# A change to a kernel

A Trainium2 kernel in raw Bass. Each change is traced through the code before it is run; then its result is given, and at the end why.

## The inputs

The reference program's inputs, by name, type and shape:

~~~text
x: float32 [128, 512]
src: int32 [2176]
dst: int32 [2176]
L0_gnn_W: float32 [8, 512, 64]
L0_gnn_a: float32 [8, 128, 1]
L0_ffn_r_w1: float32 [512, 128]
L0_ffn_r_b1: float32 [128]
L0_ffn_r_w2: float32 [128, 3]
L0_ffn_r_b2: float32 [3]
L0_ffn_wq0: float32 [512, 512]
L0_ffn_wk0: float32 [512, 512]
L0_ffn_wv0: float32 [512, 512]
L0_ffn_wo0: float32 [512, 512]
L0_ffn_wq1: float32 [512, 512]
L0_ffn_wk1: float32 [512, 256]
L0_ffn_wv1: float32 [512, 256]
L0_ffn_wo1: float32 [512, 512]
L0_ffn_wq2: float32 [512, 512]
L0_ffn_wk2: float32 [512, 64]
L0_ffn_wv2: float32 [512, 64]
L0_ffn_wo2: float32 [512, 512]
L1_gnn_norm1_g: float32 [512]
L1_gnn_norm1_b: float32 [512]
L1_gnn_norm2_g: float32 [512]
L1_gnn_norm2_b: float32 [512]
L1_gnn_W_conv: float32 [512, 512]
L1_gnn_b_conv: float32 [512]
L1_gnn_Wq: float32 [512, 512]
L1_gnn_Wk: float32 [512, 512]
L1_gnn_Wv: float32 [512, 512]
L1_gnn_Wo: float32 [512, 512]
L1_gnn_proj: float32 [256, 64]
L1_ffn_w_q: float32 [512, 512]
L1_ffn_keys: float32 [8, 256, 2, 32]
L1_ffn_weight_down_embed: float32 [2048, 512]
L1_ffn_weight_up_embed: float32 [2048, 512]
L2_gnn_virt_h: float32 [1, 512]
L2_gnn_virt_edge_index: int32 [2, 1]
L2_gnn_Wq: float32 [512, 512]
L2_gnn_Wk: float32 [512, 512]
L2_gnn_Wv: float32 [512, 512]
L2_gnn_bn_gamma: float32 [512]
L2_gnn_bn_beta: float32 [512]
L2_ffn_gate_Wk: float32 [512, 512]
L2_ffn_gate_bk: float32 [512]
L2_ffn_expert_queries: float32 [8, 512]
L2_ffn_Wqkv: float32 [8, 1536, 512]
L2_ffn_bqkv: float32 [8, 1536]
L2_ffn_Wo: float32 [8, 512, 512]
L2_ffn_bo: float32 [8, 512]
L2_ffn_g1: float32 [8, 512]
L2_ffn_be1: float32 [8, 512]
L2_ffn_W1: float32 [8, 64, 512]
L2_ffn_bf1: float32 [8, 64]
L2_ffn_W2: float32 [8, 512, 64]
L2_ffn_bf2: float32 [8, 512]
L2_ffn_g2: float32 [8, 512]
L2_ffn_be2: float32 [8, 512]
L3_gnn_W1: float32 [512, 512]
L3_gnn_b1: float32 [512]
L3_gnn_W2: float32 [512, 512]
L3_gnn_b2: float32 [512]
L3_gnn_W3: float32 [512, 512]
L3_gnn_b3: float32 [512]
L3_ffn_router_w: float32 [512, 8]
L3_ffn_router_b: float32 [8]
L3_ffn_Wi: float32 [8, 512, 2048]
L3_ffn_Wh: float32 [8, 512, 2048]
L3_ffn_b: float32 [8, 2048]
L3_ffn_Wo: float32 [8, 512, 512]
L3_ffn_bo: float32 [8, 512]
~~~

## The kernel

This version passes the check below. Parts that the changes do not touch are left out, as marked.

~~~python
from contextlib import ExitStack
import concourse.bass as bass
from concourse import mybir
F32 = mybir.dt.float32
BF16 = mybir.dt.bfloat16
I32 = mybir.dt.int32
U32 = mybir.dt.uint32
ALU = mybir.AluOpType
ACT = mybir.ActivationFunctionType
AX = mybir.AxisListType
P = 128
D = 512
CH = D // P
H = 8
DH = D // H
# ... lines 16 to 25 left out
E = 8
# ... lines 27 to 42 left out
STEPS = {
# ... lines 44 to 73 left out
    "exph_vector_steps": [("exph_k_ready", 1), ("exph_clipped", 2), ("exph_weights_ready", 2), ("exph_h_ready", 1),
                          ("gate_max_ready", 1), ("gated_ready", 1), ("gated_t_ready", 1)],
    "exph_scalar_steps": [("exph_q_ready", 1), ("exph_exp_ready", 2), ("exph_v_ready", 1),
                          ("gate_exp_ready", 1), ("router_exp_ready", 1)],
    "router_tensor_steps": [("router_scored", 1), ("router_counted", 1), ("lstm_gated_transposed", 1),
# ... lines 79 to 85 stand in the diff
LSTM_SLOTS = (((0, 1, 2, 3),), ((4, 5, 6, 7),), ((8, 10, 12, 0), (9, 11, 13, 1)), ((2, 4, 5, 6),),
              ((3, 9, 11, 13), (8, 10, 12, 7)), ((2, 4, 5, 0),))
# ... lines 88 to 93 stand in the diff
    return sum(slot in slots for step in LSTM_SLOTS[:n + 1] for slots in step)
STEP_BASE = {}
for _semaphore, _steps in STEPS.items():
    _n = 0
# ... lines 98 to 100 left out
def build(nc, A, out):
    ctx = ExitStack()
    signals = {}
    def sig(name):
        name = STEP_BASE.get(name, (name, 0))[0]
        if name not in signals:
            signals[name] = ctx.enter_context(nc.semaphore(name))
        return signals[name]
    def at(name, value):
        return sig(name), STEP_BASE.get(name, (name, 0))[1] + value
    with ctx:
# ... lines 112 to 118 left out
        erows = sb("erows", [P, 2, 5, D])
        r_w1 = erows[:, 1, 0, :].rearrange("p (c n) -> p c n", c=CH)
# ... lines 121 to 123 left out
        attn_a = erows[:, 1, 1, 0:CH * F2].rearrange("p (c n) -> p c n", c=CH)
# ... lines 125 to 138 left out
        ident = sb("ident", [P, P])
# ... lines 140 to 165 left out
        prob = prob_store[:, 0:H * P].rearrange("p (h n) -> p h n", h=H)
        prob_t = sb("prob_t", [P, H, P])
# ... lines 168 to 227 left out
        def l3_w(n, j):
            return [l3_rows(slots[j]).rearrange("p (c n) -> p c n", c=CH) for slots in LSTM_SLOTS[n]]
# ... lines 230 to 245 left out
        peer_all, peer_exp, peer_rest, peer_pick = (
            tile.rearrange("p (b n) -> p b n", b=4) for tile in (
                big[:, 0:4 * PICKS], big[:, 4 * PICKS:8 * PICKS], prob_t[:].rearrange("p h n -> p (h n)"),
                prob_store[:, 0:4 * PICKS]))
        h_t = (ctx_t, x1_t)
# ... lines 251 to 253 left out
        base8, keys8, top8, sp8, picked8, halfgate = (v[:, P + 8 * k:P + 8 * k + 8] for k in range(6))
        base_of = v[:, 2 * P:2 * P + 64].rearrange("p (e r) -> p e r", e=E)
        oh0, oh1, mask8, slot2 = (v[:, 3 * P + 8 * k:3 * P + 8 * k + 8] for k in range(4))
        gathered_t = {2: z_t[:], 3: qk_t[:, 0:CH, :], 4: z_t[:]}
# ... lines 258 to 263 stand in the diff
            return ps[:, b, :].rearrange("p (h d) -> p h d", h=H)
        def ctx_half(copy, a):
            r = slice(DH * a, DH * a + DH)
            pt = ps[r, a, 0:CH * PERF_N].rearrange("p (c n) -> p c n", c=CH)
            copy(x1_t[r, :, 0:PERF_N], pt)
            return copy(x1_t[r, :, PERF_N:P], pt[:, :, PERF_N - 1:PERF_N].broadcast_to([DH, CH, P - PERF_N]))
# ... lines 270 to 273 left out
        def _(sp):
            def load_dense(name):
# ... lines 276 to 280 left out
                if name == "peer_tables":
                    sp.dma_start(peer_down, A["peer_down"][:, :, 0:PICKS]).then_inc(s, 16)
                    sp.dma_start(peer_up, A["peer_up"][0:PICKS, :].rearrange("(c p) n -> p c n", p=P)).then_inc(s, 16)
                elif name == "l0_W":
                    sp.dma_start(slot(name)[:, 0:CH * D // 2], A[name][:, 0:CH * D // 2]) \
                        .then_inc(sig("gat_w_first_landed"), 16)
                    sp.dma_start(slot(name)[:, CH * D // 2:], A[name][:, CH * D // 2:]).then_inc(s, 16)
                else:
                    sp.dma_start(slot(name), A[name].rearrange("p c n -> p (c n)")).then_inc(s, 16)
            def load_l2(e, u):
                sp.dma_start(l2_wqk(u), A["l2_wqk"][e]).then_inc(sig(f"l2_wqk_landed{u}"), 16)
                sp.dma_start(l2_wv(u), A["l2_wv"][e]).then_inc(sig(f"l2_wv_landed{u}"), 16)
                sp.dma_start(wo_of(u), A["l2_wo"][e]).then_inc(sig(f"l2_wo_landed{u}"), 16)
                sp.dma_start(ew1[:, u], A["l2_w1"][e]).then_inc(sig(f"l2_small_landed{u}"), 16)
                sp.dma_start(ew2[:, u], A["l2_w2"][e]).then_inc(sig(f"l2_small_landed{u}"), 16)
            def load_l2_rows(e, u):
                sp.dma_start(erows[:, u], A["l2_rows"][e].rearrange("(a r) n -> a r n", a=1)
# ... lines 298 to 306 stand in the diff
            for name in DENSE[1:SLOTS]:
                load_dense(name)
            for tile, name in ((r_w1[:], "r_w1"), (r_w2[:], "r_w2"), (r_b1[:], "r_b1")):
                sp.dma_start(tile, A[name]).then_inc(sig("router_landed"), 16)
            sp.dma_start(r_b2[:], A["r_b2"]).then_inc(sig("router_landed"), 16)
            for n in range(3):
                sp.dma_start(gqa_wq_all[:, n, :], A["gqa_wq"][n]).then_inc(sig("gqa_wq_landed"), 16)
            sp.dma_start(cols[:], A["cols"]).then_inc(sig("params_landed"), 16)
            sp.dma_start(proj_t[0:DH], A["proj_t"]).then_inc(sig("params_landed"), 16)
            sp.dma_start(proj_t[DH:P], A["proj_t"]).then_inc(sig("params_landed"), 16)
            for tile, name in ((keys_t[:], "keys_t"), (bqk[:], "bqk"), (bf1[:], "bf1"), (eq_t[:], "eq_t"),
                               (be2[:], "be2"), (router_w[:], "router_w"), (lstm_b[:], "lstm_b"),
                               (lstm_bo[:], "lstm_bo")):
                sp.dma_start(tile, A[name][0] if name == "keys_t" else A[name]).then_inc(sig("late_params_landed"), 16)
            sp.dma_start(gcn_b3[:], A["gcn_b3"].broadcast_to([P, D])).then_inc(sig("late_params_landed"), 16)
            sp.dma_start(router_b[:], A["router_b"].broadcast_to([P, E])).then_inc(sig("late_params_landed"), 16)
            sp.wait_ge(*at("edges_counted", 1))
            for n in range(3):
                sp.dma_start(gqa_wk_all[:, n, :], A["gqa_wk"][n]).then_inc(sig("gqa_wk_landed"), 16)
# ... lines 326 to 328 left out
            for tile, name in ((gqa_wv, "wv"), (gqa_wo, "wo")):
                sp.dma_start(tile.rearrange("p c n -> p (c n)"), A[f"gqa_{name}"][variant]) \
# ... lines 331 to 339 left out
            def reload_wqk(n):
                sp.wait_ge(*at("l2_qk_projected", n * 2 - 2))
                sp.dma_start(l2_wqk(n % 2), A["l2_wqk"][n]).then_inc(sig(f"l2_wqk_landed{n % 2}"), 16)
            def reload_wv(n):
                sp.wait_ge(*at("l2_v_projected", n - 1))
                sp.dma_start(l2_wv(n % 2), A["l2_wv"][n]).then_inc(sig(f"l2_wv_landed{n % 2}"), 16)
# ... lines 346 to 348 left out
            for n in range(2, E):
                u = n % 2
                sp.wait_ge(*at("l2_o_projected", n * 2 - 2))
                sp.dma_start(wo_of(u), A["l2_wo"][n]).then_inc(sig(f"l2_wo_landed{u}"), 16)
# ... lines 353 to 355 left out
                sp.dma_start(ew1[:, u], A["l2_w1"][n]).then_inc(sig(f"l2_small_landed{u}"), 16)
                sp.dma_start(ew2[:, u], A["l2_w2"][n]).then_inc(sig(f"l2_small_landed{u}"), 16)
                if n + 1 < E:
                    reload_wv(n + 1)
                sp.wait_ge(*at("l2_expert_added", n - 1))
                load_l2_rows(n, u)
            sp.wait_ge(*at("l2_qk_projected", 2 * (E - 1)))
            sp.wait_ge(*at("l2_v_projected", E - 1))
# ... lines 364 to 376 stand in the diff
            load_lstm(r1, 0, 4)
            load_lstm(r1, 1, 5)
            load_lstm(r1, 2, 6)
            load_lstm(r1, 3, 7)
# ... lines 381 to 388 stand in the diff
            load_lstm(r5, 2, 13)
            sp.wait_ge(*at("l3_gates_projected", 1))
            load_lstm(r4, 3, 0)
            sp.wait_ge(*at("l3_gates_projected", 2))
            load_lstm(r5, 3, 1)
# ... lines 394 to 400 stand in the diff
            load_lstm(r3, 2, 5)
            sp.wait_ge(*at("l3_gates_projected", 6))
            load_lstm(r3, 3, 6)
            r6, r7 = (expert_of_rank(r) for r in LSTM_RANKS[4])
            sp.wait_ge(*at("l3_o_projected", 1))
            load_lstm(r6, 0, 3)
            sp.wait_ge(*at("l3_gates_projected", 7))
            load_lstm(r7, 0, 8)
            load_lstm(r6, 1, 9)
            sp.wait_ge(*at("l3_gates_projected", 8))
            load_lstm(r7, 1, 10)
            load_lstm(r6, 2, 11)
# ... lines 413 to 421 stand in the diff
            sp.wait_ge(*at("l3_gates_projected", 10))
            load_lstm(r2, 0, 2)
            sp.wait_ge(*at("l3_gates_projected", 11))
            load_lstm(r2, 1, 4)
            sp.wait_ge(*at("l3_gates_projected", 12))
# ... lines 427 to 435 left out
        def _(pool):
            pool.memset(ident[:], 0.0).then_inc(sig("pool_cleared"), 1)
# ... lines 438 to 442 left out
            pool.affine_select(out=ident[:], in_=ident[:], compare_op=ALU.not_equal, fill=1.0, base=0,
# ... lines 444 to 466 left out
            def pair_sums(k):
                for h in (2 * k, 2 * k + 1):
# ... lines 469 to 472 left out
                    pool.tensor_tensor(peer_all[:, h % 4, :].rearrange("p (i j) -> p i j", i=TOPK),
                                       topv[:, h % 4, :].unsqueeze(2).broadcast_to([P, TOPK, TOPK]),
                                       topif[:, h % 4, :].unsqueeze(1).broadcast_to([P, TOPK, TOPK]), ALU.add) \
                        .then_inc(sig("peer_sum_ready"), 1)
            def diagonal(k):
# ... lines 478 to 480 left out
                pool.tensor_scalar(x1_t[:, 0, :], ident[:], pickinv[:, 2 * k:2 * k + 1], None, ALU.mult) \
# ... lines 482 to 490 left out
            def residual_rows(n, rows_value, u):
                pool.wait_ge(*at(f"l2_rows_landed{u}", rows_value))
                pool.tensor_tensor(erows[:, u, BO, :], erows[:, u, BO, :], y[:], ALU.add) \
                    .then_inc(sig("l2_residual_ready"), 1)
            def inner_norms(n, first):
                pool.wait_ge(*at("l2_var_ready", n * 2 + first))
# ... lines 497 to 512 left out
            pool.wait_ge(*at("x_updated", 6))
            for k in range(3):
                pool.tensor_scalar(slots3[:, k * P:(k + 1) * P], iota_f[:], float(k * P), None, ALU.add) \
                    .then_inc(sig("lstm_tables_ready"), 1)
            pool.affine_select(out=upper, in_=ones[:], compare_op=ALU.is_gt, fill=0.0, base=0,
# ... lines 518 to 523 stand in the diff
            for tile, name in ((src_i[:], "src"), (dst_i[:], "dst")):
                act.dma_start(tile, A[name]).then_inc(sig("edges_landed"), 16)
            act.preload_act_table(ACT.Exp)
            def layer_norm_t(k):
                for half in range(2):
# ... lines 529 to 532 left out
            def exps(scores_max, done, n, scale, halves=range(2)):
                for a in halves:
                    act.wait_ge(*at(scores_max, n * 2 + (a + 1)))
                    for g in range(4):
                        s = 4 * a + g
                        last = nc.scalar.activation(prob[:, s, :], ps[:, 3 + a, g * P:(g + 1) * P], ACT.Exp,
                                                    bias=nmax_s[:, s:s + 1], scale=scale, accum_out=rsum[:, s:s + 1])
# ... lines 540 to 545 left out
            for h in range(H):
                if h % 4 == 0:
                    act.wait_ge(*at("gat_max_ready", h // 4 + 1))
                nc.scalar.activation(prob[:, h, :], prob[:, h, :], ACT.Exp, bias=nmax[:, h:h + 1],
                                     accum_out=rsum[:, h:h + 1]).then_inc(sig("gat_prob_ready"), 1)
            act.wait_ge(*at("gat_prob_transposed", 2))
            nc.scalar.copy(prob_t[:, 4:8, :].rearrange("p h n -> p (h n)"), bank(6)).then_inc(sig("gat_prob_t_ready1"), 1)
# ... lines 553 to 567 left out
            nc.scalar.copy(qk_t[:, 0:CH, :].rearrange("p c n -> p (c n)"), bank(0)).then_inc(sig("gqa_q_ready"), 1)
            exps("gqa_max_ready", "gqa_exps_ready", 0, DH ** -0.5)
            act.wait_ge(*at("gqa_prob_transposed", 2))
            nc.scalar.copy(prob_t[:, 4:8, :].rearrange("p h n -> p (h n)"), bank(7)).then_inc(sig("gqa_prob_t_ready1"), 1)
            act.wait_ge(*at("gqa_attended", 1))
            nc.scalar.copy(ctx_t[:].rearrange("p c n -> p (c n)"), bank(4)).then_inc(sig("gqa_ctx_t_ready"), 1)
# ... lines 574 to 576 left out
            for a in range(2):
                r = slice(DH * a, DH * a + DH)
# ... lines 579 to 589 left out
            nc.scalar.copy(ctxv[:], bank(3)).then_inc(sig("conv_h_ready"), 1)
# ... lines 591 to 594 left out
            nc.scalar.copy(prob_t[:, 4:8, :].rearrange("p h n -> p (h n)"), bank(5)).then_inc(sig("perf_q_t_ready1"), 1)
# ... lines 596 to 611 left out
            def diagonal(k):
# ... lines 613 to 615 left out
                nc.scalar.mul(x1_t[:, 1, :], ident[:], pickinv[:, 2 * k + 1:2 * k + 2]).then_inc(sig("peer_diag_ready1"), 1)
# ... lines 617 to 633 left out
            nc.scalar.copy(qk_t[:, 0:CH, :].rearrange("p c n -> p (c n)"), bank(0)).then_inc(sig("exph_q_ready"), 1)
            for a in range(2):
                act.wait_ge(*at("exph_clipped", a + 1))
                nc.scalar.activation(prob[:, 4 * a:4 * a + 4, :], prob[:, 4 * a:4 * a + 4, :], ACT.Exp,
                                     scale=DH ** -0.5).then_inc(sig("exph_exp_ready"), 1)
# ... lines 639 to 647 left out
            def prob_t_copy(n):
                act.wait_ge(*at("l2_prob_transposed", n * 2 + 2))
                nc.scalar.copy(prob_t[:, 4:8, :].rearrange("p h n -> p (h n)"), bank(6)).then_inc(sig("l2_prob_t_ready1"), 1)
            def expert_act(n, b, has_next, has_second):
                act.wait_ge(*at("l2_attended", n + 1))
                nc.scalar.copy(ctx_t[:].rearrange("p c n -> p (c n)"), bank(b)).then_inc(sig("l2_ctx_t_ready"), 1)
# ... lines 654 to 659 left out
                nc.scalar.copy(x1_t[:].rearrange("p c n -> p (c n)"), bank(7)).then_inc(sig("l2_x1_t_ready"), 1)
# ... lines 661 to 666 left out
                nc.scalar.activation(h2[:], bank(7), ACT.Gelu).then_inc(sig("l2_h2_ready"), 1)
# ... lines 668 to 673 left out
            nc.scalar.activation(gate8[:], gate8[:], ACT.Exp, bias=small[:, 0:1], scale=D ** -0.5,
# ... lines 675 to 695 left out
            gate_tiles = (prob[:, 0:4, :], prob[:, 4:8, :], prob_t[:, 0:4, :])
            def dense_gate(n, j, e):
                bias, scale, first = ((lstm_hb, 0.5, 0), (lstm_b, 1.0, 8), (lstm_hb, 0.5, 12))[j]
                act.wait_ge(*at("l3_gates_projected", n * 3 + (j + 1)))
                if j == 2 and n:
                    act.wait_ge(*at("l3_h_ready", n))
                for c in range(CH):
                    last = nc.scalar.activation(gate_tiles[j][:, c, :], ps[:, j, c * P:(c + 1) * P], ACT.Tanh,
# ... lines 704 to 712 stand in the diff
                    .then_inc(sig("l3_cell_tanh_ready"), 1)
            def gathered_copy(n):
                act.wait_ge(*at("l3_gathered", routed_before(n) + 1))
                nc.scalar.copy(gathered_t[n].rearrange("p c n -> p (c n)"), bank(5)).then_inc(sig("l3_gathered_t_ready"), 1)
            def routed_h_copy(n):
                act.wait_ge(*at("l3_h_transposed", routed_before(n) + 1))
                nc.scalar.copy(h_t[n % 2][:].rearrange("p c n -> p (c n)"), bank(6)).then_inc(sig("l3_h_t_ready"), 1)
# ... lines 720 to 725 left out
            first = expert_of_rank(LSTM_RANKS[1][0])
            second = expert_of_rank(LSTM_RANKS[5][0])
            for j in range(3):
                dense_gate(1, j, first)
# ... lines 730 to 752 left out
        def _(pe):
            def weights(name):
                pe.wait_ge(*at(f"dense_landed{DENSE.index(name) % SLOTS}", landed[name]))
            def keep_clock(b, times=8):
                for _ in range(times):
                    pe.matmul(ps[:, b, 3 * P:4 * P], ident[:], ident[:], start=True, stop=True)
            def layer_norm_transpose(k):
                for half in range(2):
                    pe.wait_ge(*at("y_ready", 2 * k + half + 1))
                    for c in range(2):
                        f = (2 * half + c) * P
                        last = pe.transpose(ps[:, 7 - half, c * P:(c + 1) * P], y[:, f:f + P], ident[:])
                    last.then_inc(sig("y_transposed"), 1)
            def project_term(b, in_t, w, c):
                return pe.matmul(bank(b), in_t[:, c, :], w[:, c, :], start=(c == 0), stop=(c == CH - 1))
            def project(b, in_t, w):
                for c in range(CH):
                    last = project_term(b, in_t, w, c)
                return last
            def project_t(b, in_t, w, chunks=CH, first=0, n=P):
                for m in range(chunks):
                    for c in range(CH):
                        last = pe.matmul(ps[:, b, m * n:(m + 1) * n], w[:, c, (first + m) * P:(first + m + 1) * P],
                                         in_t[:, c, 0:n], start=(c == 0), stop=(c == CH - 1))
                return last
            def scores(done):
                for g in range(4):
                    for a in range(2):
                        r = slice(DH * a, DH * a + DH)
# ... lines 782 to 785 left out
            def transpose_half(ready, done, n, a, b):
                pe.wait_ge(*at(ready, n * 2 + (a + 1)))
                for g in range(4):
                    last = pe.transpose(ps[:, b, g * P:(g + 1) * P], prob[:, 4 * a + g, :], ident[:])
                last.then_inc(sig(done), 1)
            def attend(b, ready0, ready1, n):
                for a in range(2):
                    pe.wait_ge(*at((ready0, ready1)[a], n + 1))
                for g in range(4):
                    for a in range(2):
                        h = 2 * g + a
                        last = pe.matmul(ps[DH * a:DH * a + DH, b, g * P:(g + 1) * P], v[:, h * DH:(h + 1) * DH],
                                         prob_t[:, 4 * a + g, :], start=True, stop=True)
                return last
            def residual_first(banks, updated):
                pe.wait_ge(*at("x_updated", updated))
                for half, b in enumerate(banks):
                    pe.matmul(ps[:, b, 0:D // 2], ident[:], x[:, half * D // 2:(half + 1) * D // 2], start=True, stop=False)
            def residual_project(banks, in_t, w, chunks):
                for half, b in enumerate(banks):
                    for c in range(chunks):
                        last = pe.matmul(ps[:, b, 0:D // 2], in_t[:, c, :], w[:, c, half * D // 2:(half + 1) * D // 2],
                                         start=False, stop=(c == chunks - 1))
                    last.then_inc(sig("residual_summed"), 1)
            def residual_quarters(banks, updated):
                pe.wait_ge(*at("x_updated", updated))
                for c, b in enumerate(banks):
                    pe.matmul(ps[:, b, 0:P], ident[:], x[:, c * P:(c + 1) * P], start=True, stop=False)
            def residual_transposed(banks, first):
                for c, b in enumerate(banks):
                    pe.wait_ge(*at("bn_out_ready", first + c + 1))
                    pe.matmul(ps[:, b, 0:P], z_t[:, c, :], ident[:], start=False, stop=True) \
                        .then_inc(sig("residual_summed"), 1)
            def transpose_rows(b, rows):
                for c in range(CH):
                    last = pe.transpose(ps[:, b, c * P:(c + 1) * P], rows[:, c * P:(c + 1) * P], ident[:])
# ... lines 822 to 851 left out
            for c in range(CH):
                last = pe.matmul(bank(0).rearrange("p (m n) -> p m n", m=CH), y_t[:, c, :], gat_w[:, :, c, :],
# ... lines 854 to 857 left out
            for h in range(H):
                if h >= 4:
                    pe.wait_ge(*at("gat_prob_ready", h + 1))
                last = pe.transpose(ps[:, 5 + h // 4, h % 4 * P:(h % 4 + 1) * P], prob[:, h, :], ident[:])
# ... lines 862 to 864 left out
            for h in range(H):
                if h % 4 == 0:
                    pe.wait_ge(*at(f"gat_prob_t_ready{h // 4}", 1))
                last = pe.matmul(ps[:, 0, h * DH:(h + 1) * DH], prob_t[:, h, :], v[:, h * DH:(h + 1) * DH],
# ... lines 869 to 887 left out
            pe.transpose(ps[:, 5, 0:P], cnt_sd[:], ident[:]).then_inc(sig("counts_transposed"), 1)
# ... lines 889 to 900 left out
            pe.transpose(ps[:, 6, P:2 * P], gcn_ds[:], ident[:]).then_inc(sig("adjacency_transposed"), 1)
# ... lines 902 to 944 left out
            pe.transpose(ps[0:4, 2, P:2 * P], small[:, 4:8], ident[:]).then_inc(sig("perf_kmax_transposed"), 1)
# ... lines 946 to 1008 left out
            project_t(5, y_t, matrix("peer_wq"), chunks=2, first=2).then_inc(sig("peer_q_projected"), 1)
            pe.wait_ge(*at("peer_q_ready", 1))
            pe.wait_ge(*at("late_params_landed", 160))
            for r in range(4):
                rows = slice(32 * r, 32 * r + 32)
# ... lines 1014 to 1065 left out
            for a in range(2):
                r = slice(DH * a, DH * a + DH)
# ... lines 1068 to 1075 left out
            for a in range(2):
                pe.wait_ge(*at("exph_weights_ready", a + 1))
                for g in range(4):
                    last = pe.matmul(ps[:, 5 + a, g * (DH + 1):(g + 1) * (DH + 1)], prob_t[:, 4 * a + g, :],
# ... lines 1080 to 1131 left out
            def x1_transposes(n):
                for c in range(CH):
                    if c % 2 == 0:
                        pe.wait_ge(*at("l2_x1_ready", n * 2 + (c // 2 + 1)))
                    last = pe.transpose(ps[:, 7, c * P:(c + 1) * P], x1[:, c * P:(c + 1) * P], ident[:])
# ... lines 1137 to 1143 left out
            def expert_h2(n, u):
                pe.wait_ge(*at("l2_h1_ready", n + 1))
                pe.matmul(bank(7), h1_t[:], ew2[:, u, :], start=True, stop=True).then_inc(sig("l2_h2_projected"), 1)
# ... lines 1147 to 1180 left out
            pe.transpose(ps[0:E, 7, 0:P], gated[:], ident[:]).then_inc(sig("gated_transposed"), 1)
            expert_v(0, (2, 3))
            pe.wait_ge(*at("gated_t_ready", 1))
            pe.matmul(bank(7), gated_t[:], be2[:], start=True, stop=True).then_inc(sig("be2_shared"), 1)
# ... lines 1185 to 1235 left out
                    last.then_inc(sig("gcn_mixed" if k < 2 else "residual_summed"), 1)
            keep_clock(7, times=7)
            layer_norm_transpose(7)
            pe.wait_ge(*at("y_t_ready", 8))
# ... lines 1240 to 1260 stand in the diff
                    if LSTM_STEPS[n] == DENSE_STEP:
                        last = project_t(j, y_t, l3_w(n, j)[0])
# ... lines 1263 to 1269 stand in the diff
                    pe.wait_ge(*at("gather_ready", 1))
                g = routed_before(n)
                step_slots = gather[:, SLOT_STEP[n] * P:(SLOT_STEP[n] + 1) * P]
                if g:
# ... lines 1274 to 1277 left out
            def lstm_transpose(n):
                pe.wait_ge(*at("l3_h_ready", n + 1))
                transpose_rows(6, routed_h[n]).then_inc(sig("l3_h_transposed"), 1)
            def lstm_out(n, chunks=range(CH)):
                if 0 in chunks:
                    if LSTM_STEPS[n] == DENSE_STEP:
                        pe.wait_ge(*at("l3_h_ready", n + 1))
                    else:
                        pe.wait_ge(*at("l3_h_t_ready", routed_before(n) + 1))
                    weights_landed(n, 3)
                    if n > 1:
                        pe.wait_ge(*at("l3_expert_added", n - 1))
                if LSTM_STEPS[n] == DENSE_STEP:
# ... lines 1291 to 1297 stand in the diff
                if n == 2:
                    pe.wait_ge(*at("l3_scatter_ready", 1))
                    pe.wait_ge(*at("lstm_bo_added", 1))
                pe.wait_ge(*at("l3_expert_added", n + 1))
                pe.matmul(bank(7), scatter[:, SLOT_STEP[n] * P:(SLOT_STEP[n] + 1) * P], routed_out[n],
# ... lines 1303 to 1307 left out
            def first_gate(chunks):
                for m in chunks:
                    for c in range(CH):
                        last = pe.matmul(ps[:, 0, m * P:(m + 1) * P], l3_w(0, 0)[0][:, c, m * P:(m + 1) * P], y_t[:, c, :],
                                         start=(c == 0), stop=(c == CH - 1))
# ... lines 1313 to 1319 stand in the diff
            lstm_gates(0, (1,))
            pe.wait_ge(*at("lstm_gated_ready", 1))
            pe.transpose(ps[0:E, 5, 0:P], gated[:], ident[:]).then_inc(sig("lstm_gated_transposed"), 1)
            lstm_gates(0, (2,))
            pe.wait_ge(*at("lstm_gated_t_ready", 1))
            pe.matmul(bank(7), gated_t[:], lstm_bo[:], start=True, stop=True).then_inc(sig("lstm_bo_shared"), 1)
# ... lines 1326 to 1329 left out
            pe.wait_ge(*at("scatter_rows_ready", 1))
            for k in range(3):
                last = pe.transpose(ps[:, 6, k * P:(k + 1) * P], scatter_rows[:, k * P:(k + 1) * P], ident[:])
# ... lines 1333 to 1352 left out
        def _(dve):
            settle = dve.drain
            def layer_norm(k):
# ... lines 1356 to 1361 left out
                for half in (slice(0, D // 2), slice(D // 2, D)):
                    dve.tensor_scalar(y[:, half], x[:, half], ln_mv[:, 0:1], ln_rstd[:], ALU.subtract, ALU.mult) \
                        .then_inc(sig("y_ready"), 1)
            def layer_norm_routed(k):
# ... lines 1366 to 1373 left out
                for half in (slice(0, D // 2), slice(D // 2, D)):
# ... lines 1375 to 1394 left out
            def node_statistics(in_t, chunks=range(CH)):
                settle()
                for c in chunks:
                    dve.bn_stats(bn_st[:, c, 0:6], in_t[:, c, :])
            def batch_norm(k, in_t, gamma, beta):
# ... lines 1400 to 1412 left out
                for c in range(CH):
                    dve.tensor_scalar(z_t[:, c, :], in_t[:, c, :], bn_scale[:, c:c + 1], bn_shift[:, c:c + 1],
                                      ALU.mult, ALU.add).then_inc(sig("bn_out_ready"), 1)
            def maxima(scored, done, n, scale):
                for a in range(2):
                    s = slice(4 * a, 4 * a + 4)
                    dve.wait_ge(*at(scored, n * 2 + (a + 1)))
                    dve.tensor_reduce(nmax[:, s], bank_chunks(3 + a), AX.X, ALU.max, negate=True)
                    settle()
                    dve.tensor_scalar(nmax_s[:, s], nmax[:, s], scale, None, ALU.mult).then_inc(sig(done), 1)
            def normalise(exps_done, done, n, halves=range(2)):
                for a in halves:
                    s = slice(4 * a, 4 * a + 4)
# ... lines 1426 to 1428 left out
                    dve.tensor_tensor(prob[:, s, :], prob[:, s, :], rinv[:, s].unsqueeze(2).broadcast_to([P, 4, P]),
# ... lines 1430 to 1448 left out
            for k, ends in enumerate((src_f, dst_f)):
                dve.tensor_tensor(one_hot[:, k, :, :],
                                  iota_f[:].unsqueeze(1).broadcast_to([P, EDGES_PER_PARTITION, P]),
                                  ends[:].unsqueeze(2).broadcast_to([P, EDGES_PER_PARTITION, P]),
                                  ALU.is_equal).then_inc(sig("one_hot_ready"), 1)
# ... lines 1454 to 1456 left out
            for a in range(2):
                dve.tensor_tensor(gat_r[32:32 + H, 4 * a:4 * a + 4, :], gat_r[32:32 + H, 4 * a:4 * a + 4, :],
                                  ps[32:32 + H, 2, 0:P].unsqueeze(1).broadcast_to([H, 4, P]), ALU.mult) \
# ... lines 1460 to 1463 left out
            dve.tensor_tensor(gat_cap[:], ps[:, 5, 0:P], ident[:], ALU.add)
# ... lines 1465 to 1469 left out
            for a in range(2):
                s = slice(4 * a, 4 * a + 4)
                dve.wait_ge(*at("gat_scored", a + 1))
                dve.tensor_tensor(prob[:, s, :], bank_chunks(3 + a), gat_cap[:].unsqueeze(1).broadcast_to([P, 4, P]),
                                  ALU.min)
                settle()
                dve.scalar_tensor_tensor(prob[:, s, :], prob[:, s, :], 0.2, prob[:, s, :], ALU.mult, ALU.max)
                settle()
                dve.tensor_reduce(nmax[:, s], prob[:, s, :], AX.X, ALU.max, negate=True).then_inc(sig("gat_max_ready"), 1)
            dve.wait_ge(*at("gat_h_projected", 1))
            dve.tensor_copy(v[:, 0:D], bank(0)).then_inc(sig("gat_h_ready"), 1)
            dve.wait_ge(*at("gat_prob_transposed", 1))
            dve.tensor_copy(prob_t[:, 0:4, :].rearrange("p h n -> p (h n)"), bank(5)).then_inc(sig("gat_prob_t_ready0"), 1)
# ... lines 1483 to 1486 left out
            dve.tensor_tensor(ctxv[:].rearrange("p (h d) -> p h d", h=H), bank_heads(0),
                              rinv[:].unsqueeze(2).broadcast_to([P, H, DH]), ALU.mult)
            settle()
            dve.tensor_reduce(small[:, 0:1], ctxv[:], AX.X, ALU.max, negate=True).then_inc(sig("gat_out_ready"), 1)
# ... lines 1491 to 1537 left out
            dve.tensor_copy(qk_t[:, CH:, :].rearrange("p c n -> p (c n)"), bank(1)).then_inc(sig("gqa_k_ready"), 1)
# ... lines 1539 to 1541 left out
            dve.tensor_copy(v[:, 0:D], bank(2)).then_inc(sig("gqa_v_ready"), 1)
            dve.wait_ge(*at("gqa_prob_transposed", 1))
            dve.tensor_copy(prob_t[:, 0:4, :].rearrange("p h n -> p (h n)"), bank(5)).then_inc(sig("gqa_prob_t_ready0"), 1)
# ... lines 1545 to 1553 left out
            dve.tensor_copy(x1_t[:].rearrange("p c (a n) -> p c a n", a=2),
                            y_t[:, :, 0:PERF_N].unsqueeze(2).broadcast_to([P, CH, 2, PERF_N])).then_inc(sig("perf_rows_ready"), 1)
# ... lines 1556 to 1568 left out
            dve.tensor_tensor(prob[:], qk_t[:], qk_t[:], ALU.mult).then_inc(sig("perf_sq_ready"), 1)
            def row_maxima(out, w):
                dve.tensor_reduce(out, ps[:, 4 + 2 * w:6 + 2 * w, :].rearrange("p b (g m) -> p (b g) m", m=PERF_M),
                                  AX.X, ALU.max).then_inc(sig("perf_kmax_ready" if w else "perf_qmax_ready"), 1)
# ... lines 1573 to 1597 left out
            dve.tensor_copy(prob_t[:, 0:4, :].rearrange("p h n -> p (h n)"), bank(4)).then_inc(sig("perf_q_t_ready0"), 1)
# ... lines 1599 to 1679 left out
            dve.tensor_scalar(x1_t[:, 0, :], ident[:], pickinv[:, H - 2:H - 1], None, ALU.mult) \
# ... lines 1681 to 1689 left out
            dve.tensor_copy(qk_t[:, CH:, :].rearrange("p c n -> p (c n)"), bank(1)).then_inc(sig("exph_k_ready"), 1)
            clip = 5.0 * DH ** 0.5
            for a in range(2):
                dve.wait_ge(*at("exph_scored", a + 1))
                dve.tensor_scalar(prob[:, 4 * a:4 * a + 4, :].rearrange("p h n -> p (h n)"), bank(3 + a), -clip, clip,
                                  ALU.max, ALU.min).then_inc(sig("exph_clipped"), 1)
            for a in range(2):
                s = slice(4 * a, 4 * a + 4)
                dve.wait_ge(*at("exph_exp_ready", a + 1))
                dve.tensor_tensor(prob_t[:, s, :], prob[:, s, :], cnt_sd[:].unsqueeze(1).broadcast_to([P, 4, P]), ALU.mult) \
# ... lines 1700 to 1707 left out
            for a in range(2):
                last = dve.tensor_tensor(hd[:, :, a, :], num[:, a, :, 0:DH], zz[:, a, :].unsqueeze(2).broadcast_to([P, 4, DH]),
# ... lines 1710 to 1729 left out
            def v_bias(n, u, it):
                dve.wait_ge(*at(f"l2_rows_landed{u}", it * 16 + 16))
                dve.wait_ge(*at("l2_v_projected", n + 1))
                dve.tensor_tensor(v[:, 0:D], bank(2), erows[:, u, BV, :], ALU.add).then_inc(sig("l2_v_ready"), 1)
            def statistics(rows):
                settle()
                dve.bn_stats(ln_st[:, 0:6], rows[:])
# ... lines 1737 to 1741 left out
            def prob_t_copy(n):
                dve.wait_ge(*at("l2_prob_transposed", n * 2 + 1))
                dve.tensor_copy(prob_t[:, 0:4, :].rearrange("p h n -> p (h n)"), bank(5)).then_inc(sig("l2_prob_t_ready0"), 1)
            def expert_dve(n, u, next_it, has_next, has_second):
# ... lines 1746 to 1750 left out
                for half in range(2):
                    r = slice(half * D // 2, (half + 1) * D // 2)
                    dve.wait_ge(*at("l2_o_projected", n * 2 + (half + 1)))
                    dve.tensor_tensor(t1[:, r], ps[:, 5 + half, 0:D // 2], erows[:, u, BO, r], ALU.add)
# ... lines 1755 to 1757 left out
                dve.scalar_tensor_tensor(x1[:], t1[:], ln_mv[:, 0:1], erows[:, u, G1, :], ALU.subtract, ALU.mult)
                settle()
                dve.wait_ge(*at("l2_rstd_ready", n * 2 + 1))
                for half in (slice(0, D // 2), slice(D // 2, D)):
                    dve.scalar_tensor_tensor(x1[:, half], x1[:, half], ln_rstd[:], erows[:, u, BE1, half], ALU.mult,
# ... lines 1763 to 1774 left out
                dve.scalar_tensor_tensor(t1[:], t1[:], ln_mv[:, 0:1], erows[:, u, G2, :], ALU.subtract, ALU.mult)
# ... lines 1776 to 1778 left out
                dve.scalar_tensor_tensor(acc[:] if has_next else x[:], t1[:], rg[:], acc[:], ALU.mult, ALU.add) \
                    .then_inc(sig("l2_expert_added" if has_next else "x_updated"), 1)
# ... lines 1781 to 1788 left out
            dve.tensor_reduce(small[:, 2:3], gate8[:], AX.X, ALU.max, negate=True)
# ... lines 1790 to 1798 left out
            dve.tensor_scalar(gated[:], iota_f[:, 0:E], gidxf[:, 0:1], gtop[:, 0:1], ALU.is_equal, ALU.mult)
            dve.tensor_scalar(small[:, 8:16], iota_f[:, 0:E], gidxf[:, 1:2], gtop[:, 1:2], ALU.is_equal, ALU.mult)
# ... lines 1801 to 1814 left out
            dve.tensor_tensor(acc[:], x[:], bank(7), ALU.add).then_inc(sig("l2_h2_ready"), 1)
# ... lines 1816 to 1840 left out
            dve.tensor_scalar(oh0, iota_f[:, 0:E], gidxf[:, 0:1], None, ALU.is_equal)
            dve.tensor_scalar(oh1, iota_f[:, 0:E], gidxf[:, 1:2], None, ALU.is_equal)
# ... lines 1843 to 1845 left out
            dve.wait_ge(*at("router_counted", 1))
            dve.scalar_tensor_tensor(keys8[:, 1:E], ps[:, 6, 9:16], 8.0, iota_f[:, 1:E], ALU.mult, ALU.subtract)
            settle()
            dve.max(top8, keys8)
# ... lines 1850 to 1856 stand in the diff
            dve.tensor_tensor(base_of, base_of, base8.unsqueeze(1).broadcast_to([P, E, E]), ALU.mult)
# ... lines 1858 to 1863 stand in the diff
            dve.tensor_tensor(oh1, oh1, sp8, ALU.mult)
            settle()
            dve.tensor_reduce(slot2[:, 0:1], oh0, AX.X, ALU.add)
            dve.tensor_reduce(slot2[:, 1:2], oh1, AX.X, ALU.add)
            dve.wait_ge(*at("router_exp_ready", 1))
            dve.tensor_tensor(small[:, 4:5], gate8[:, 0:1], gate8[:, 1:2], ALU.add)
            dve.tensor_scalar(gated[:], iota_f[:, 0:E], gidxf[:, 0:1], gate8[:, 0:1], ALU.is_equal, ALU.mult)
            dve.tensor_scalar(small[:, 8:16], iota_f[:, 0:E], gidxf[:, 1:2], gate8[:, 1:2], ALU.is_equal, ALU.mult)
# ... lines 1872 to 1879 left out
            dve.tensor_scalar(gather, slots3, slot2[:, 0:1], None, ALU.is_equal)
            settle()
            dve.scalar_tensor_tensor(gather, slots3, slot2[:, 1:2], gather, ALU.is_equal, ALU.add)
            def lstm_cell(n):
                dve.wait_ge(*at("l3_gate_ready", n * 3 + 2))
                dve.scalar_tensor_tensor(t1[:], prob[:, 0:4, :].rearrange("p c n -> p (c n)"), 1.0,
                                         prob[:, 4:8, :].rearrange("p c n -> p (c n)"), ALU.add, ALU.mult) \
                    .then_inc(sig("l3_cell_ready"), 1)
            def lstm_hidden(n):
                rows = routed_h[n][:] if n in routed_h else h_t[n % 2][:].rearrange("p c n -> p (c n)")
                dve.wait_ge(*at("l3_gate_ready", n * 3 + 3))
                dve.wait_ge(*at("l3_cell_tanh_ready", n + 1))
# ... lines 1892 to 1905 stand in the diff
                return dve.scalar_tensor_tensor(acc[:], bank(3 + n % 2), gate, acc[:], ALU.mult, ALU.add)
            def routed_out_copy(n):
                if n == 4:
                    dve.wait_ge(*at("l3_scattered", 1))
                dve.wait_ge(*at("l3_o_projected", n + 1))
                dve.tensor_copy(routed_out[n], bank(3 + n % 2)).then_inc(sig("l3_expert_added"), 1)
# ... lines 1912 to 1916 left out
            dve.memset(small[:, 3:4], 0.0).then_inc(sig("gather_ready"), 1)
            lstm_cell(0)
            dve.tensor_scalar(scatter_rows, slots3, slot2[:, 0:1], halfgate[:, 0:1], ALU.is_equal, ALU.mult)
            dve.tensor_scalar(scatter_rows1, slots3, slot2[:, 1:2], halfgate[:, 1:2], ALU.is_equal, ALU.mult)
# ... lines 1921 to 1926 stand in the diff
            second = expert_of_rank(LSTM_RANKS[5][0])
# ... lines 1928 to 1951 stand in the diff
            lstm_hidden(5)
            routed_out_copy(4)
            settle()
            dve.wait_ge(*at("l3_scattered", 3))
            dve.tensor_tensor(acc[:], acc[:], bank(7), ALU.add)
            lstm_add(5, gate8[:, bass.ds(second, 1)]).then_inc(sig("x_updated"), 1)
def lay_out(inputs):
# ... lines 1959 to 1966 left out
    swap = lambda w: np.swapaxes(w, -1, -2)
    o = {"x": a["x"], "src": a["src"].reshape(P, -1), "dst": a["dst"].reshape(P, -1)}
    o["l0_W"] = by_partition(a["L0_gnn_W"].transpose(1, 0, 2).reshape(D, D)) \
        .reshape(P, CH, CH, P).swapaxes(1, 2).reshape(P, CH * D)
# ... lines 1971 to 1974 left out
    for k in ("wq", "wk", "wv", "wo"):
# ... lines 1976 to 1978 left out
        if k in ("wq", "wk"):
            w = w.reshape(3, P, CH, CH, P).swapaxes(2, 3)
# ... lines 1981 to 2009 left out
    o["gcn_b3"] = a["L3_gnn_b3"].reshape(1, D)
    o["router_w"] = by_partition(a["L3_ffn_router_w"])
    o["router_b"] = a["L3_ffn_router_b"].reshape(1, E)
    wi = by_partition(a["L3_ffn_Wi"])
# ... lines 2014 to 2020 stand in the diff
        "L1_gnn_norm1_g", "L1_gnn_norm1_b", "L1_gnn_norm2_g", "L1_gnn_norm2_b", "L1_gnn_b_conv",
        "L2_gnn_bn_gamma", "L2_gnn_bn_beta", "L2_ffn_gate_bk", "L3_gnn_b1", "L3_gnn_b2")]))
    return {k: np.ascontiguousarray(w) for k, w in o.items()}
def kernel(**inputs):
# ... lines 2025 to 2035 left out
~~~

## The check

Each version is built for the chip and then run in the instruction-level simulator with its race detector on. The run must end, and the outputs must be finite and agree with the reference within bounds. A version can fail by a data race, a semaphore race, a deadlock, NaN or inf, wrong values, a read of memory that it has not written, or a refusal by the build. The simulator fills memory that was never written with NaN and refuses most reads of bytes that still belong to an earlier tile.

## Change 1, to the kernel above

~~~diff
--- before.py
+++ after.py
@@ -79,7 +79,7 @@
                             ("lstm_bo_shared", 1), ("scatter_transposed", 1)],
     "router_vector_steps": [("lstm_hb_ready", 1), ("router_mask_ready", 1), ("router_order_ready", 1),
                             ("router_max_ready", 1), ("lstm_gated_ready", 1), ("lstm_gated_t_ready", 1),
-                            ("gather_ready", 1), ("scatter_rows_ready", 1)],
+                            ("gather_ready", 1), ("scatter_rows_ready", 1), ("l3_bias_choice_ready", 1)],
 }
 DENSE_STEP, PAIR_STEP, SINGLE_STEP = range(3)
 LSTM_STEPS = (DENSE_STEP, DENSE_STEP, PAIR_STEP, SINGLE_STEP, PAIR_STEP, DENSE_STEP)
@@ -88,6 +88,8 @@
 LSTM_RANKS = (None, (0,), (3, 4), (2,), (5, 6), (1,))
 SLOT_BASE = (-1000.0, -1000.0, 128.0, 0.0, 64.0, 256.0, 320.0, -1000.0)
 SLOT_STEP = {2: 0, 3: 1, 4: 2}
+BIAS_SPANS = ((0, 64), (64, 128), (128, 256), (256, 320), (320, 384))
+LSTM_TABLES = 3 + 1 + E + len(BIAS_SPANS) + 3
 def routed_before(n):
     return sum(kind != DENSE_STEP for kind in LSTM_STEPS[:n])
 def loads_until(n, slot):
@@ -258,6 +260,10 @@
         routed_h = {2: x1, 3: h2, 4: x1}
         routed_out = {2: ctxv[:], 3: qk_t[:, CH:2 * CH, :].rearrange("p c n -> p (c n)"), 4: ctxv[:]}
         order = sb("order", [P, E], U32)
+        bias_table = erows[:, 0, 0, :]
+        bias_spans, bias_choice = (erows[:, 0, k, 0:3 * P] for k in (1, 2))
+        group_ident, group_base = (erows[:, 0, 3, 8 * k:8 * k + 8] for k in range(2))
+        bias_base = erows[:, 0, 3, 16:17]
         def bank(b):
             return ps[:, b, :]
         def bank_heads(b):
@@ -298,9 +304,6 @@
                              .broadcast_to([P, 5, D])).then_inc(sig(f"l2_rows_landed{u}"), 16)
             def load_lstm(e, j, slot):
                 sp.dma_start(l3_rows(slot), A["l3_w"][e][j]).then_inc(sig(f"l3_landed{slot}"), 16)
-            def load_biases(e, u, rows):
-                sp.dma_start(erows[rows, u, 0:3, :], A["l3_brow"][e].rearrange("(a r) n -> a r n", a=1)
-                             .broadcast_to([rows.stop - rows.start, 3, D])).then_inc(sig(f"l3_biases_landed{u}"), 16)
             sp.dma_start(x[:], A["x"]).then_inc(sig("x_landed"), 16)
             load_dense("l0_W")
             sp.dma_start(attn_a, A["gat_a"]).then_inc(sig("gat_a_landed"), 16)
@@ -364,13 +367,15 @@
             sp.wait_ge(*at("l2_o_projected", 2 * (E - 1)))
             for j in range(4):
                 load_lstm(0, j, j)
+            sp.wait_ge(*at("l2_expert_added", E - 1))
+            for j in range(3):
+                sp.dma_start(bias_table[32 * j:32 * j + E, :], A["l3_btab"][j]).then_inc(sig("l3_bias_table_landed"), 16)
             sp.wait_ge(*at("l2_qk_projected", 2 * E))
             sp.wait_ge(*at("l2_v_projected", E))
             sp.wait_ge(*at("l2_o_projected", 2 * E))
             sp.wait_ge(*at("gcn_h_projected", 6))
             sp.wait_ge(*at("x_updated", 6))
             sp.wait_ge(*at("router_order_ready", 1))
-            low, high, whole = slice(0, DH), slice(DH, P), slice(0, P)
             def expert_of_rank(r):
                 return sp.value_load(order[0:1, r:r + 1], min_val=0, max_val=E - 1)
             r1 = expert_of_rank(LSTM_RANKS[1][0])
@@ -381,8 +386,6 @@
             r4, r5 = (expert_of_rank(r) for r in LSTM_RANKS[2])
             load_lstm(r4, 0, 8)
             load_lstm(r5, 0, 9)
-            load_biases(r4, 0, low)
-            load_biases(r5, 0, high)
             load_lstm(r4, 1, 10)
             load_lstm(r5, 1, 11)
             load_lstm(r4, 2, 12)
@@ -394,7 +397,6 @@
             r3 = expert_of_rank(LSTM_RANKS[3][0])
             sp.wait_ge(*at("l3_gates_projected", 3))
             load_lstm(r3, 0, 2)
-            load_biases(r3, 1, whole)
             sp.wait_ge(*at("l3_gates_projected", 4))
             load_lstm(r3, 1, 4)
             sp.wait_ge(*at("l3_gates_projected", 5))
@@ -413,9 +415,6 @@
             sp.wait_ge(*at("l3_gates_projected", 9))
             load_lstm(r7, 2, 12)
             load_lstm(r6, 3, 13)
-            sp.wait_ge(*at("l3_z_ready", 3))
-            load_biases(r6, 0, low)
-            load_biases(r7, 0, high)
             sp.wait_ge(*at("l3_o_projected", 2))
             load_lstm(r7, 3, 7)
             r2 = expert_of_rank(LSTM_RANKS[5][0])
@@ -518,6 +517,12 @@
                                pattern=[[1, P]], channel_multiplier=-1).then_inc(sig("lstm_tables_ready"), 1)
             for r in range(E):
                 pool.memset(base8[:, r:r + 1], SLOT_BASE[r]).then_inc(sig("lstm_tables_ready"), 1)
+            for first, end in BIAS_SPANS:
+                pool.memset(bias_spans[:, first:end], float(first)).then_inc(sig("lstm_tables_ready"), 1)
+            for j in range(3):
+                r = slice(32 * j, 32 * j + 32)
+                pool.tensor_scalar(group_ident[r], ident[r, 32 * j:32 * j + E], 0.0, None, ALU.add) \
+                    .then_inc(sig("lstm_tables_ready"), 1)
             layer_norm_rstd(7)
         @block.scalar
         def _(act):
@@ -704,9 +709,11 @@
                                                 bias=bias[:, bass.ds(e * 16 + (first + c), 1)], scale=scale)
                 last.then_inc(sig("l3_gate_ready"), 1)
             def routed_gate(n, j):
-                flat = gate_tiles[j].rearrange("p c n -> p (c n)")
-                act.wait_ge(*at("l3_z_ready", 3 * routed_before(n) + j + 1))
-                nc.scalar.activation(flat, flat, ACT.Tanh, scale=(0.5, 1.0, 0.5)[j]).then_inc(sig("l3_gate_ready"), 1)
+                act.wait_ge(*at("l3_gates_projected", n * 3 + (j + 1)))
+                if j == 2:
+                    act.wait_ge(*at("l3_h_ready", n))
+                nc.scalar.activation(gate_tiles[j].rearrange("p c n -> p (c n)"), bank(j), ACT.Tanh,
+                                     scale=(0.5, 1.0, 0.5)[j]).then_inc(sig("l3_gate_ready"), 1)
             def cell_tanh(n):
                 act.wait_ge(*at("l3_cell_ready", n + 1))
                 nc.scalar.activation(prob_t[:, 4:8, :].rearrange("p c n -> p (c n)"), t1[:], ACT.Tanh, scale=0.5) \
@@ -1240,21 +1247,29 @@
             pe.wait_ge(*at("x_updated", 7))
             def bank_taken(n, j):
                 if n:
-                    if LSTM_STEPS[n - 1] == DENSE_STEP:
-                        pe.wait_ge(*at("l3_gate_ready", 3 * (n - 1) + j + 1))
-                    else:
-                        pe.wait_ge(*at("l3_z_ready", 3 * routed_before(n - 1) + j + 1))
+                    pe.wait_ge(*at("l3_gate_ready", 3 * (n - 1) + j + 1))
             def weights_landed(n, j):
                 for slots in LSTM_SLOTS[n]:
                     pe.wait_ge(*at(f"l3_landed{slots[j]}", 16 * loads_until(n, slots[j])))
-            def column_halves(b, in_t, w):
+            def routed_biases(n):
+                if routed_before(n) == 0:
+                    pe.wait_ge(*at("l3_bias_table_landed", 48))
+                    pe.wait_ge(*at("l3_bias_choice_ready", 1))
+                bank_taken(n, 2)
+                for j in range(3):
+                    r = slice(32 * j, 32 * j + E)
+                    pe.matmul(bank(j), bias_choice[r, SLOT_STEP[n] * P:(SLOT_STEP[n] + 1) * P], bias_table[r, :],
+                              start=True, stop=False)
+            def column_halves(b, in_t, w, started):
                 tiles = [(slice(DH * a, DH * a + DH), w[a]) for a in range(2)] if len(w) == 2 else [(slice(0, P), w[0])]
                 for c in range(CH):
                     for cols_of, w_of in tiles:
                         last = pe.matmul(ps[cols_of, b, :], in_t[:, c, cols_of], w_of[:, c, :],
-                                         start=(c == 0), stop=(c == CH - 1))
+                                         start=(c == 0 and not started), stop=(c == CH - 1))
                 return last
             def lstm_gates(n, gates=range(3)):
+                if LSTM_STEPS[n] != DENSE_STEP:
+                    routed_biases(n)
                 for j in gates:
                     bank_taken(n, j)
                     weights_landed(n, j)
@@ -1263,7 +1278,7 @@
                     else:
                         if j == 0:
                             pe.wait_ge(*at("l3_gathered_t_ready", routed_before(n) + 1))
-                        last = column_halves(j, gathered_t[n], l3_w(n, j))
+                        last = column_halves(j, gathered_t[n], l3_w(n, j), True)
                     last.then_inc(sig("l3_gates_projected"), 1)
             def lstm_gather(n):
                 if routed_before(n) == 0:
@@ -1291,7 +1306,7 @@
                     for c in chunks:
                         last = project_term(3 + n % 2, h_t[n % 2], l3_w(n, 3)[0], c)
                 else:
-                    last = column_halves(3 + n % 2, h_t[n % 2], l3_w(n, 3))
+                    last = column_halves(3 + n % 2, h_t[n % 2], l3_w(n, 3), False)
                 if CH - 1 in chunks:
                     last.then_inc(sig("l3_o_projected"), 1)
             def lstm_scatter(n):
@@ -1313,7 +1328,7 @@
                 return last
             first_gate((0, 1))
             pe.wait_ge(*at("router_mask_ready", 1))
-            pe.wait_ge(*at("lstm_tables_ready", 12))
+            pe.wait_ge(*at("lstm_tables_ready", LSTM_TABLES))
             pe.matmul(ps[:, 6, 8:16], ones[:], mask8, start=True, stop=True)
             pe.matmul(ps[:, 6, 16:24], upper, mask8, start=True, stop=True).then_inc(sig("router_counted"), 1)
             first_gate((2, 3)).then_inc(sig("l3_gates_projected"), 1)
@@ -1850,7 +1865,7 @@
             settle()
             dve.max_index(order[:], top8, keys8).then_inc(sig("router_order_ready"), 1)
             dve.tensor_copy(gated[:], gtop[:]).then_inc(sig("router_max_ready"), 1)
-            dve.wait_ge(*at("lstm_tables_ready", 12))
+            dve.wait_ge(*at("lstm_tables_ready", LSTM_TABLES))
             dve.tensor_tensor(base_of, keys8.unsqueeze(2).broadcast_to([P, E, E]),
                               top8.unsqueeze(1).broadcast_to([P, E, E]), ALU.is_equal)
             settle()
@@ -1858,6 +1873,7 @@
             settle()
             dve.tensor_reduce(sp8, base_of, AX.X, ALU.add)
             settle()
+            dve.tensor_tensor(group_base, sp8, group_ident, ALU.mult)
             dve.tensor_tensor(sp8, sp8, ps[:, 6, 16:24], ALU.add)
             settle()
             dve.tensor_tensor(oh0, oh0, sp8, ALU.mult)
@@ -1892,14 +1908,6 @@
                 dve.scalar_tensor_tensor(rows, prob_t[:, 0:4, :].rearrange("p c n -> p (c n)"), 1.0,
                                          prob_t[:, 4:8, :].rearrange("p c n -> p (c n)"), ALU.add, ALU.mult) \
                     .then_inc(sig("l3_h_ready"), 1)
-            def routed_bias(n, j):
-                g = routed_before(n)
-                if j == 0:
-                    dve.wait_ge(*at(f"l3_biases_landed{g % 2}", (32, 16, 64)[g]))
-                dve.wait_ge(*at("l3_gates_projected", n * 3 + (j + 1)))
-                tile = (prob[:, 0:4, :], prob[:, 4:8, :], prob_t[:, 0:4, :])[j]
-                dve.tensor_tensor(tile.rearrange("p c n -> p (c n)"), bank(j), erows[:, g % 2, j, :], ALU.add) \
-                    .then_inc(sig("l3_z_ready"), 1)
             def lstm_add(n, gate):
                 settle()
                 dve.wait_ge(*at("l3_o_projected", n + 1))
@@ -1921,6 +1929,10 @@
             lstm_hidden(0)
             settle()
             dve.tensor_tensor(scatter_rows, scatter_rows, scatter_rows1, ALU.add).then_inc(sig("scatter_rows_ready"), 1)
+            dve.tensor_reduce(bias_base, group_base, AX.X, ALU.add)
+            settle()
+            dve.tensor_scalar(bias_choice, bias_spans, bias_base, None, ALU.is_equal) \
+                .then_inc(sig("l3_bias_choice_ready"), 1)
             dve.wait_ge(*at("lstm_bo_shared", 1))
             dve.tensor_tensor(acc[:], x[:], bank(7), ALU.add).then_inc(sig("lstm_bo_added"), 1)
             first = expert_of_rank(LSTM_RANKS[1][0])
@@ -1928,24 +1940,15 @@
             lstm_cell(1)
             lstm_hidden(1)
             lstm_add(0, gate8[:, 0:1]).then_inc(sig("l3_expert_added"), 1)
-            routed_bias(2, 0)
-            routed_bias(2, 1)
             lstm_cell(2)
-            routed_bias(2, 2)
             lstm_hidden(2)
             dve.wait_ge(*at("scatter_transposed", 1))
             dve.tensor_copy(scatter, ps[:, 6, 0:3 * P]).then_inc(sig("l3_scatter_ready"), 1)
             lstm_add(1, gate8[:, bass.ds(first, 1)]).then_inc(sig("l3_expert_added"), 1)
-            routed_bias(3, 0)
-            routed_bias(3, 1)
             lstm_cell(3)
-            routed_bias(3, 2)
             lstm_hidden(3)
             routed_out_copy(2)
-            routed_bias(4, 0)
-            routed_bias(4, 1)
             lstm_cell(4)
-            routed_bias(4, 2)
             lstm_hidden(4)
             routed_out_copy(3)
             lstm_cell(5)
@@ -2014,7 +2017,7 @@
     o["l3_w"] = np.stack([wi[..., 0:D], wi[..., 2 * D:3 * D], wi[..., 3 * D:4 * D], by_partition(a["L3_ffn_Wo"])], axis=1) \
         .reshape(E, 4, P, CH * D)
     b = a["L3_ffn_b"].reshape(E, 4, D)
-    o["l3_brow"] = b[:, (0, 2, 3)]
+    o["l3_btab"] = b[:, (0, 2, 3)].swapaxes(0, 1)
     o["lstm_b"] = columns(a["L3_ffn_b"]).reshape(P, -1)
     o["lstm_bo"] = a["L3_ffn_bo"]
     o["cols"] = columns(np.stack([a[k] for k in (
~~~

### Trace

1. Hunks, in order.
- `router_vector_steps` gains `l3_bias_choice_ready`, the ninth value.
- New `BIAS_SPANS` and `LSTM_TABLES`.
- New views of `erows[:, 0]`: row 0 `bias_table`, row 1 `bias_spans`, row 2 `bias_choice`, row 3 `group_ident` (0:8), `group_base` (8:16), `bias_base` (16).
- `load_biases`, its five calls, `low/high/whole` and SP's wait on `l3_z_ready` 3 are removed.
- SP loads `bias_table` in three DMAs after `l2_expert_added` 7.
- Pool adds five memsets and three `tensor_scalar` on `lstm_tables_ready`.
- `routed_gate` reads `bank(j)` and writes the gate tile itself.
- PE: `bank_taken` always uses `l3_gate_ready`; `routed_biases` starts banks 0 to 2; `column_halves` takes `started`.
- The PE and DVE waits on `lstm_tables_ready` go from 12 to `LSTM_TABLES`.
- DVE adds the `group_base` product, the `bias_base` reduce and the `bias_choice` compare; `routed_bias` is removed.
- `l3_brow` becomes `l3_btab`, shape [3, E, D].

2. Counts. Pool increments `lstm_tables_ready` 3 + 1 + 8 + 5 + 3 = 20 times, and `LSTM_TABLES` is 20. Both waiters ask for the full count. Whether that name sits inside a `STEPS` group is left out. `l3_bias_table_landed` reaches 3 × 16 = 48, and PE waits for 48. `l3_bias_choice_ready` is incremented after `scatter_rows_ready` in DVE order, matching its place in the list.

3. Is `erows[:, 0]` free when the new writes arrive? With `u = n % 2`, expert 6 is the last user of slot 0. `l2_expert_added` rises for experts 0 to 6, and expert 7 raises `x_updated` instead. So the value 7 is reachable and marks the end of expert 6, and SP waits for it before the table DMA. Pool's writes to rows 1 and 3 stand behind `pool.wait_ge(*at("x_updated", 6))`, the same gate SP uses before the ranked loads. Whether the left-out lines 121 to 123 and 125 to 138 hold other views of `erows` is not shown.

4. Who writes each new name before its first read? Pool writes `group_ident[r]` for partitions 0:32, 32:64 and 64:96. DVE reads all 128 partitions. Partitions 96:128 of row 3 hold what `load_l2_rows` broadcast over `[P, 5, D]`, so the bytes are written and finite, under the same tensor `erows`. The matmuls read only partitions `32j:32j+8` of `bias_choice` and `bias_table`, exactly the rows the DMAs fill. `bias_spans` is covered 0:384 by the five spans without a gap.

5. Values. Before the count is added, `sp8[p, e]` is the slot base of expert e. `group_ident` is 1 at partition 32j+e, column e, so `bias_base[32j+e]` is that base. Step 2 takes columns 0:128, with spans 0 and 64, which are `SLOT_BASE[3]` and `SLOT_BASE[4]`, ranks (3, 4). Step 3 takes 128:256, base 128, rank 2. Step 4 takes 256:384, bases 256 and 320, ranks (5, 6). Bases of -1000 match no span. Each slot column selects one expert's bias row, as the old `low`/`high` loads did.

6. The new matmul. `bias_choice[r, 128 columns]` is [8, 128] and `bias_table[r, :]` is [8, 512]. Both start at partition 0, 32 or 64, and the output is one whole fp32 bank. The three row tiles write three different banks. The Trainium skill, "PSUM — Partial Sum Buffer", states that a starting matmul clears the bank's bits on the quadrants it writes and sets them for its own columns. Here that is all four quadrants and 512 columns, so both 64-partition halves of `column_halves(..., True)` accumulate onto the bias. The output projection passes `False` and still starts at c = 0. The calls of `lstm_gates` for routed steps are left out, so one call per step is not shown.

7. Banks 0 to 2 against ACT's reads. `bank_taken(n, 2)` waits for `l3_gate_ready` 3n: 6, 9 and 12 for n = 2, 3 and 4. That value is raised by gate (n-1, 2), the last of the three reads of the previous step. For n = 5 the per-gate waits are 13, 14 and 15. ACT reads `bank(j)` after `l3_gates_projected` 3n+j+1, for example 7, 8 and 9 at n = 2.

8. Waits lost with `routed_bias`. The gate tiles now change writer from DVE to ACT. `prob_t[:, 0:4]` is read by `lstm_hidden(n-1)`, and the new line `act.wait_ge(*at("l3_h_ready", n))` covers it. `prob[:, 0:8]` is read by `lstm_cell(n-1)`. ACT's call order is left out and unchanged. In the old code `routed_gate(n, 0)` waited for `l3_z_ready`, raised after `lstm_hidden(n-1)`, which needs `cell_tanh(n-1)`. That version ended, so `cell_tanh(n-1)` and its wait on `l3_cell_ready` n come first on ACT. The removed SP wait guarded only the bias reload, which is also gone.

9. A cycle? `l3_bias_choice_ready` follows `lstm_hidden(0)`, which needs only the gates of step 0, and PE issues those before step 2. `l3_h_ready` n comes before `lstm_cell(n)` on DVE and does not depend on gate (n, 2). No printed wait closes a loop.

10. Neighbours of the added DVE instructions. `tensor_reduce(bias_base, group_base, ...)` has several `settle()` calls between it and the write of `group_base`. A `settle()` also separates it from the compare that uses `bias_base` as a pointer scalar. The first insertion is different:
`dve.tensor_tensor(group_base, sp8, group_ident, ALU.mult)`
`dve.tensor_tensor(sp8, sp8, ps[:, 6, 16:24], ALU.add)`
The first reads `v[:, 152:160]` and the next overwrites those bytes. The `settle()` stands before the pair and the next one after it. The first carries no `then_inc`, and no wait lies between them. Is the read ordered before the write? The Trainium skill, "VectorE: DVE Perf Modes", states that the per-op drain is not a visibility fence, and that an instruction which is not held may start before earlier ones finish. Both instructions start in quadrant 0, and the PSUM input starts where the earlier read of `ps[:, 6, 9:16]` did, so none of the hold conditions is shown. For a write after a read on this engine the Trainium skill does not say that queue order suffices. No printed line orders the two accesses to `sp8`.

11. Pool's neighbours. The five memsets write disjoint columns, and the three copies write disjoint partitions. They read `ident`, written at the start of the kernel, long before the `x_updated` 6 wait. All Pool operands are in SBUF.

12. Weighing. Counts, shapes, values, bank hand-over and gate-tile reuse all close on printed lines or on the order the old version forced. The one open place is the read of `sp8` followed directly by its overwrite. It occurs on every schedule, in the router phase, before any routed matmul. In-order streaming may well leave the values right, so the doubt is whether the pair counts as unordered. The unprinted PE call order ranks below it as only a possibility. The forecast is a data race on `sp8`, with a pass as the next most likely result.

Verdict before the run: it fails with a data race (chance of passing: 42 in 100).

### Result

The version failed with a data race.

~~~text
RaceCondition: Serialization hazard (Pool instruction with Q7 core 2 reading SBUF partitions 32-47 then Pool instruction with Q7 core 0 reading SBUF partitions 32-47): the earlier instruction is Pool instruction #63 and engine Pool is only synchronized with Pool instructions through #58 when the current instruction issues; two Q7 cores both reading, or both writing, the same 16 SBUF partitions at the same time can corrupt data and hang the Pool engine (seen on trn2 hardware). Make the Pool engine wait for the earlier instruction's completion before it issues the current one.
Earlier instruction:
I-573 :  PL TensorScalarAffineSelect out=[dt.float32@v_set:[[520, 128], [1, 128]]] in=[R[Pool_zero], dt.float32@ones_set:[[128, 128], [1, 128]]] base=0 pattern=[[1, 128]] channel_multiplier=-1 compare_op=AluOpType.is_gt fill_value=nan  update:S[lstm_tables_ready]++1
Current instruction:
I-588 :  PL TensorScalarPtr out=[dt.float32@erows_set+165376:[[5120, 32], [1, 8]]] in=[dt.float32@ident_set+4128:[[128, 32], [1, 8]], 0] op0=AluOpType.add reverse0=False op1=AluOpType.bypass reverse1=False apply_transpose=False is_tensor_scalar_addr=False is_scalar_tensor_tensor=False is_tensor_tensor_scan=False negate_second_output=False  update:S[lstm_tables_ready]++1
~~~

## Trying a fix

The message names Pool's `affine_select` into `upper` (#63, I-573) and I-588. After I-573 come eight `base8` memsets, five `bias_spans` memsets and the `j = 0` copy, so I-588 is the added `tensor_scalar` with `j = 1`; ident offset 4128 is 32 × 128 + 32. Q7 cores count from an operand's start partition, so core 0 reads partitions 32-47 there, while core 2 may still read them for I-573. Pool is synchronized only through #58. The memsets' writes on those partitions clash likewise, as does `j = 2`. The repair must complete 3 + 1 + 8 + 5 = 17 increments before the loop, and all 20 before `layer_norm_rstd(7)`, which likely covers all partitions. Copies within the loop touch disjoint partitions and need no wait between them.

~~~diff
--- before.py
+++ after.py
@@ -520,8 +520,10 @@
             for first, end in BIAS_SPANS:
                 pool.memset(bias_spans[:, first:end], float(first)).then_inc(sig("lstm_tables_ready"), 1)
+            pool.wait_ge(*at("lstm_tables_ready", LSTM_TABLES - 3))
             for j in range(3):
                 r = slice(32 * j, 32 * j + 32)
                 pool.tensor_scalar(group_ident[r], ident[r, 32 * j:32 * j + E], 0.0, None, ALU.add) \
                     .then_inc(sig("lstm_tables_ready"), 1)
+            pool.wait_ge(*at("lstm_tables_ready", LSTM_TABLES))
             layer_norm_rstd(7)
         @block.scalar
~~~

The wait for 17 puts every earlier table instruction before the shifted copies, and the wait for 20 puts those copies before later Pool work. Pool itself raises each awaited count earlier in its own order, so no cycle arises and LSTM_TABLES stays 20. The first fault could hide another: the direct overwrite of `sp8`, or the new matmuls in banks 0 to 2. The matmuls look ordered, so a pass is likelier than not. Chance of passing: 82 in 100.

The patched version passed the check.

The run confirms that the two waits, with all three copies kept, clear the reported fault; the patched version was not run on a chip. The patch cures the fault. It also holds back the `j = 0` copy, which starts at partition 0 and would need no wait behind the memsets. The wait for 20 rests on the left-out body of `layer_norm_rstd`, and no run tested it alone, so it is not proven needed.

## Why change 1 failed

The rule comes from the message: two Q7 cores must not both read, or both write, the same 16 partitions at once, even in different tensors. The Trainium skill, "GPSIMD Engine Reference", states that consecutive Pool instructions are no barrier between cores. Before the change, the printed Pool instructions behind the `affine_select` started at partition 0, so each core kept its own partitions. The message reports corruption and hangs on trn2 hardware.

The trace in hindsight. The outcome was reached by a wrong cause. Step 10 decided it, blaming the DVE read of `sp8` before its overwrite. The patched version keeps that pair unchanged and passes, so the check does not count it as a race; a chip was not run. Step 12 is false: "The one open place is the read of `sp8`". The copies that start at partitions 32 and 64 were open. Step 11 holds true facts but closed Pool on disjoint writes, without asking which core serves such a copy. The counts 20 and 48, the waits 6, 9, 12 and `v[:, 152:160]` recount correctly. Steps 3, 6 and 8 rested on left-out lines; the patched version keeps those places and passes in the simulator.

To carry over. When a change adds a Pool compute instruction with an operand that starts at another partition than those of nearby Pool instructions, find which Q7 core serves each 16 partitions. Look for an earlier or later Pool instruction in which a different core reads partitions that the new one reads, or writes partitions that it writes, in any tensor, with no Pool wait on the earlier one's completion in between.
